# A change to a kernel

A Trainium2 kernel in raw Bass for eight cores. Each change is traced through the code before it is run; then its result is given, and at the end why.

## The inputs

From the reference program:

~~~python
kernel_name = 'mk_seq_postln_d1_jaxref_1024_6555d8'
def setup_inputs(seed: int = 0):
    np.random.seed(seed)
    _w = jnp.asarray
    def _L0_attn_setup():
        import jax, jax.numpy as jnp
        import numpy as np
        B, S, D, H = (2, 2048, 1024, 16)
        HD = D // H
        key = jax.random.key(seed)
        k1, k2, k3 = jax.random.split(key, 3)
        x = jax.random.normal(k1, (B, S, D), dtype=jnp.float32)
        c_attn_kernel = 0.02 * jax.random.normal(k2, (3 * D, D), dtype=jnp.float32)
        c_attn_bias = jnp.zeros((3 * D,), dtype=jnp.float32)
        c_proj_kernel = 0.02 * jax.random.normal(k3, (D, D), dtype=jnp.float32)
        c_proj_bias = jnp.zeros((D,), dtype=jnp.float32)
        return {'hidden_states': x, 'c_attn_kernel': c_attn_kernel, 'c_attn_bias': c_attn_bias, 'c_proj_kernel': c_proj_kernel, 'c_proj_bias': c_proj_bias}
    _L0_attn_in = _L0_attn_setup()
    def _L0_ffn_setup():
        import jax, jax.numpy as jnp
        import numpy as np
        N_EMBD = 1024
        N_STATE = 4096
        key = jax.random.key(seed)
        k_x, k_w1, k_b1, k_w2, k_b2 = jax.random.split(key, 5)
        x = jax.random.normal(k_x, (4, 2048, N_EMBD), dtype=jnp.float32)
        w1 = jax.random.normal(k_w1, (N_EMBD, N_STATE), dtype=jnp.float32) * (1.0 / np.sqrt(N_EMBD))
        b1 = jax.random.normal(k_b1, (N_STATE,), dtype=jnp.float32) * 0.02
        w2 = jax.random.normal(k_w2, (N_STATE, N_EMBD), dtype=jnp.float32) * (1.0 / np.sqrt(N_STATE))
        b2 = jax.random.normal(k_b2, (N_EMBD,), dtype=jnp.float32) * 0.02
        return {'x': x, 'w1': w1, 'b1': b1, 'w2': w2, 'b2': b2}
    _L0_ffn_in = _L0_ffn_setup()
    _d = {
        "L0_attn_hidden_states": _L0_attn_in["hidden_states"],
        "L0_attn_c_attn_kernel": _L0_attn_in["c_attn_kernel"],
        "L0_attn_c_attn_bias": _L0_attn_in["c_attn_bias"],
        "L0_attn_c_proj_kernel": _L0_attn_in["c_proj_kernel"],
        "L0_attn_c_proj_bias": _L0_attn_in["c_proj_bias"],
        "L0_ffn_w1": _L0_ffn_in["w1"],
        "L0_ffn_b1": _L0_ffn_in["b1"],
        "L0_ffn_w2": _L0_ffn_in["w2"],
        "L0_ffn_b2": _L0_ffn_in["b2"],
    }
    _x0 = _d["L0_attn_hidden_states"]
    _d["L0_attn_hidden_states"] = jax.random.normal(jax.random.fold_in(jax.random.key(seed), 1), (8, 4096, 1024), dtype=_x0.dtype)
    del _x0
    return _d
~~~

## The kernel

This version passes the check below. Parts that the changes do not touch are left out, as marked.

~~~python
import numpy as np
import ml_dtypes
from collections import deque
import concourse.bass as bass
import concourse.mybir as mybir
from concourse.bass_utils import run_bass_kernel_spmd
F32 = mybir.dt.float32
BF16 = mybir.dt.bfloat16
AF = mybir.ActivationFunctionType
ALU = mybir.AluOpType
AX = mybir.AxisListType
S = 4096
D = 1024
FF = 4096
NPAIR = 8
NG = 8
QB = 512
NKT = 32
TB = 256
NP = 7
NB = S // TB
EPS = 1e-5
HB = 2 * S + 32 * 260
HALF = 12
REST = 20
HA = 128 * HALF
LATE = 5
# ... lines 28 to 34 left out
UNITS = [(p, g, j) for p, g in BLOCKS for j in range(4 * g + 3)]
NU = len(UNITS)
ROUNDS = 2 * NB
XR = 5
# ... lines 39 to 44 left out
class Plan:
    def __init__(self):
        self.steps = []
        self.count = {}
        self.at = {}
        self.start_of = {}
        self.end_of = {}
        for i, (p, g, j) in enumerate(UNITS):
            if j == 0:
                self.start_of[p, g] = i
            self.end_of[p] = i
        self.late = self.start_of[LATE, 0]
        self.wa_next = 0
# ... lines 58 to 63 stand in the diff
        self.bank_free = [None, None]
        self.bank_next = 0
        self.bank_open = [False, False]
        self.sq_next = 0
# ... lines 68 to 70 left out
        self.wqk_done = {}
        self.wv_done = {}
# ... lines 73 to 84 left out
        self.loaded_at = {}
# ... lines 86 to 89 left out
        self.x2b_free = [None, None]
# ... lines 91 to 95 left out
    def tick(self, sem, *event, by=1):
        self.count[sem] = self.count.get(sem, 0) + by
        self.at[event] = (sem, self.count[sem])
    def step(self, *what):
        self.steps.append(what)
    def load(self, sem, *event):
        self.tick(sem, *event, by=16)
# ... lines 103 to 117 left out
    def bank(self, opens=False):
        i = self.bank_next
        if self.bank_open[i]:
            i = 1 - i
        self.bank_next = 1 - i
        self.bank_open[i] = opens
        return i
# ... lines 125 to 216 left out
    def qk_pairs(self, p, g):
        def part(n):
            def go():
                if n == 0:
                    self.bank_open[0] = self.bank_open[1] = True
                self.step("qkp", p, g, n, tuple(self.bank_free))
                if n == 7:
                    self.tick("bank_full", "qkh", p, g)
                if n == 15:
                    self.tick("bank_full", "qkf", p, g)
                    for qi in range(2):
                        self.tick("bank_out", "qk", p, qi, g)
                        self.bank_free[qi] = ("qk", p, qi, g)
                    for qi in range(2):
                        self.tick("squared", "sq", p, qi, g)
                    self.step("qkp_out", p, g, tuple(self.sq_free))
                    self.wqk_done[p] = ("qkf", p, g)
                    self.bank_open[0] = self.bank_open[1] = False
                    if g == NG - 1 and p + 2 < NPAIR:
                        self.load(f"wqk{p % 2}", "wqk", p + 2)
                        self.step("load_wqk", p + 2)
                    self.ready = self.now + 2
                return n == 7
            return go
        return self.paired(1.0, part)
    def norm_pair(self, p, g):
        def go():
            for qi in range(2):
                self.tick("bank_full", "sum", p, qi, g)
                self.step("sum", p, qi, g, qi, qi, self.bank_free[qi])
                self.sq_free[qi] = ("sum", p, qi, g)
                self.tick("bank_out", "max", p, qi, g)
                self.bank_free[qi] = ("max", p, qi, g)
            self.bound(p, g)
            self.ready = self.now + 2
        self.heads.add(go)
        return [(3.0, go)]
    def v_pairs(self, vp, a):
        def part(n):
            def go():
                if n == 0:
                    self.bank_open[0] = self.bank_open[1] = True
                self.step("vpp", vp, a, n, tuple(self.bank_free))
                if n == 7:
                    self.tick("bank_full", "vh", vp, a)
                if n == 15:
                    self.tick("bank_full", "vf", vp, a)
                    for b in range(2):
                        self.tick("bank_out", "v", vp, a + b)
                        self.bank_free[b] = ("v", vp, a + b)
                    self.wv_done[vp] = ("vf", vp, a)
                    self.bank_open[0] = self.bank_open[1] = False
                    if a == NKT - 2 and vp < 2:
                        self.load(f"wv{vp % 2}", "wv", vp + 2)
                        self.step("load_wv", vp + 2)
                    self.ready = self.now + 1
                return n == 7
            return go
        return self.paired(0.5, part)
    def add(self, steps, need, free):
        self.fill.extend((c, go, need, free) for c, go in steps)
    def defer(self, units, do):
        self.later.append((self.now + units, do))
# ... lines 280 to 283 left out
    def run_fill(self, i, upto=None):
# ... lines 285 to 296 left out
        while self.fill:
            c, go, need, free = self.fill[0]
# ... lines 299 to 333 left out
    def turn(self, k):
# ... lines 335 to 340 left out
        def stored():
            self.load(f"at{k % 4}", "attn", k)
            self.step("store_at", k)
        def there():
            self.turned_g = g
            self.next_at()
# ... lines 347 to 355 stand in the diff
        self.tick("scores", "scores", i)
        self.alternate[1] = True
    def exp(self, i):
# ... lines 359 to 365 left out
    def attention(self):
# ... lines 367 to 373 left out
        self.add(work, start_of[1, 0], 0)
        self.add(tail, start_of[1, 0], 2)
        tail, last_need, free = [], 0, start_of[1, 0]
        for need, (work, nxt) in early:
            if tail:
                self.add(work[:4] + tail, last_need, free)
                self.add(work[4:], need, free)
            else:
                self.add(work, need, free)
# ... lines 383 to 403 stand in the diff
            self.unit_starts(i)
            self.run_halves()
            if i + 1 < NU:
# ... lines 407 to 417 left out
            waiting.append(i)
            hold = 3 if UNITS[waiting[0]][2] == 0 and i + 1 < NU else 2
# ... lines 420 to 438 left out
        while self.turns:
            self.turn(self.turns.popleft()[1])
        self.run_later()
# ... lines 442 to 464 stand in the diff
        after.update({self.end_of[6] + 2 + 9 * c: 6 + c for c in range(3)})
        if i in after:
            self.load_wb(i)
    def load_wa(self, i, gap):
        c = self.wa_next
        if c in (0, 8) or i >= self.wa_at[c - 1] + gap:
            self.wa_next = c + 1
            self.wa_at[c] = i
            self.load(f"wa_{c}", "wa", c)
# ... lines 474 to 479 left out
    def load_x(self, m):
        n, c = divmod(m, 2)
        self.load(f"xr{m % XR}", "xr", n, c)
        self.step("load_x", n, c)
# ... lines 484 to 486 left out
        self.loaded_at[n] = self.now
# ... lines 488 to 493 left out
    def bias(self, n, c):
        self.tick("pooled", "bias", n, c)
        self.step("bias", n, c)
    def norm(self, n, c):
        for what in ("stats", "stats", "mean", "var"):
            self.tick("normed", what, n, c)
        self.tick("pooled", "rstd", n, c)
        self.tick("normed", "shift", n, c)
# ... lines 502 to 518 stand in the diff
        self.step("store", n, c)
        if m + XR < 2 * ROUNDS:
            if self.inside_attention:
                self.defer(5, lambda: self.load_x(m + XR))
            else:
                self.load_x(m + XR)
    def store_x2T(self, n):
        self.load(f"sx{at_place(n)}", "sx", n)
        self.step("store_x2T", n)
    def inside(self):
# ... lines 529 to 543 stand in the diff
        def part(k):
            def go():
                if k == 0:
                    self.bank_open[0] = self.bank_open[1] = True
                self.step("in_proj", n, c, k, tuple(self.bank_free))
                if k == 7:
                    self.tick("bank_full", "projh", n, c)
                if k == 15:
                    self.tick("bank_full", "projf", n, c)
                    for oh in range(2):
                        self.tick("bank_out", "y", n, c, oh)
                        self.bank_free[oh] = ("y", n, c, oh)
                    self.step("in_proj_out", n, c)
                    self.norm1(n, c)
                    self.bank_open[0] = self.bank_open[1] = False
                    self.ready = self.now + 2
                    if c == 1:
                        self.done_at["proj", n] = self.now
                        self.at_free[n] = ("projf", n, 1)
                        self.next_at()
                return k == 7
            return go
        return self.paired(1.0, part)
    def in_turn(self, n):
        out = []
        for c in range(2):
            def go(c=c):
                u = self.bank()
                self.tick("bank_full", "xturned", n, c)
                self.step("xturn", n, c, 4 + u, self.bank_free[u], self.x2t_free.get(n - 1), n - 1)
                self.x2b_free[c] = ("xturned", n, c)
                self.tick("bank_out", "x2T", n, c)
                self.bank_free[u] = ("x2T", n, c)
                if c == 1:
                    self.store_x2T(n)
                self.ready = self.now + 1
            self.heads.add(go)
            out.append((2.0, go))
        return out
    def in_f1(self, n):
        def go():
            for hc in range(HALF):
                self.step("in_f1", n, hc, self.bank_free[hc % 2])
                self.tick("f1_full", "f1", n, hc)
                self.tick("gelu", "gelu", n, hc)
                self.bank_free[hc % 2] = ("gelu", n, hc)
            self.x2t_free[n] = ("f1", n, HALF - 1)
            self.burst = 2
            return True
        self.heads.add(go)
        return [(0.0, go)]
    def in_f2(self, n, c):
        def part(k):
            def go():
                if k == 0:
                    self.bank_open[0] = self.bank_open[1] = True
                self.step("in_f2", n, c, k, tuple(self.bank_free))
                if k == HALF - 1:
                    self.tick("bank_full", "f2h", n, c)
                if k == 2 * HALF - 1:
                    self.tick("bank_full", "f2f", n, c)
                    for oh in range(2):
                        self.tick("bank_out", "acc", n, c, oh)
                        self.bank_free[oh] = ("acc", n, c, oh)
                    self.step("in_f2_out", n, c)
                    self.bank_open[0] = self.bank_open[1] = False
                    self.ready = self.now + 2
                    self.store(n, c)
                    if c == 1:
                        self.bias(n + 2, 0)
                        self.bias(n + 2, 1)
                return k == HALF - 1
            return go
        out = [(1.0, part(k)) for k in range(2 * HALF)]
        self.heads.add(out[0][1])
        return out
# ... lines 620 to 659 left out
        n, hc = BEHIND[ui]
# ... lines 661 to 672 left out
    def finish(self, n):
# ... lines 674 to 682 left out
    def ffn(self):
# ... lines 684 to 690 left out
        for ui, (n, hc) in enumerate(BEHIND):
            last = hidden(n) - 1
# ... lines 693 to 714 left out
            if hc == last:
                steps = self.proj_steps(n + 2) if n + 2 < NB else []
# ... lines 717 to 739 left out
class Queue:
# ... lines 741 to 745 left out
    def wait_ge(self, sem, value):
        if self.passed.get(sem, 0) >= value:
            return
        self.passed[sem] = value
        if not self.on_instruction:
            self.eng.wait_ge(sem, value)
            return
        if self.next and self.next[0] is not sem:
            self.eng.wait_ge(*self.next)
        self.next = (sem, value)
# ... lines 756 to 760 left out
def build_nc():
    nc = bass.Bass("TRN2", target_bir_lowering=False)
    def din(name, shape):
        return nc.dram_tensor(name, shape, F32, kind="ExternalInput").ap()
# ... lines 765 to 768 left out
    wp_d = din("wp", [D, D])
    w1_d = din("w1", [D, FF])
    w2_d = din("w2", [FF, D])
# ... lines 772 to 780 left out
    idb_d = nc.inline_tensor(np.eye(128, dtype=np.float32).astype(ml_dtypes.bfloat16), "idb")
# ... lines 782 to 785 left out
    idb = sb("idb_s", 128, BF16)
# ... lines 787 to 792 left out
    lnst = sb("lnst", 256, F32)
    cexp = sb("cexp", 4, F32)
    rden = sb("rden", 32, F32)
    bvb = sb("bvb", D, F32)
    bigA = sb("xT", 8 * S, BF16)
# ... lines 798 to 800 left out
    bigC = sb("work", 19968, BF16)
# ... lines 802 to 811 left out
    def cut(cols):
        a = bigC[:, c_at[0] : c_at[0] + cols]
# ... lines 814 to 816 left out
    pbuf = [cut(1024) for _ in range(NP)]
    attN = [cut(512) for _ in range(3)]
    attC = [cut(512) for _ in range(4)]
    sq = [cut(512) for _ in range(2)]
    both = c_at[0]
# ... lines 822 to 834 stand in the diff
    w1b += [va[1][:, 2560 * i : 2560 * i + 2560] for i in range(3)]
    w1b += [third[:, 2560 * i : 2560 * i + 2560] for i in range(3)]
    w2b = [bigB[:, 2048 * i : 2048 * i + 2048] for i in range(4)]
# ... lines 838 to 850 stand in the diff
        return PS[:, 512 * i : 512 * i + 512]
    plan = Plan()
    steps = plan.steps
    sems = {name: nc.alloc_semaphore("s_" + name) for name in plan.count}
    def at(*event):
        name, value = plan.at[event]
        return sems[name], value
    t, v, sc, gp, sy = nc.tensor, nc.vector, nc.scalar, nc.gpsimd, nc.sync
    end_values = ("values", NU - 1)
    def rows(n, c):
        return xbuf[(2 * n + c) % XR]
    def tensor_program():
        pe = Queue(t, True)
        def two_tiles(lhs0, rhs0, out0, lhs1, rhs1, out1, start, stop):
            x = t.matmul(out0, lhs0, rhs0, start=start, stop=stop, skip_group_check=True)
            y = t.matmul(out1, lhs1, rhs1, start=start, stop=stop, skip_group_check=True)
            return x, y
# ... lines 868 to 909 left out
        def half(i, swap, first, acc_free):
# ... lines 911 to 920 left out
            for jt, a0, q0 in tiles(g, j):
                for c in range(q0 // 128, 4):
                    for r in range(2):
                        h = r ^ swap
                        o = 130 * NKT * (p % 2) + 130 * jt + 65 * h
                        rows = slice(64 * r, 64 * r + 64)
# ... lines 927 to 933 left out
        for kind, *a in steps:
# ... lines 935 to 960 left out
            elif kind == "v":
                vp, ta, h, u, free = a
                if h == 0:
                    pe.wait_ge(*at(*free))
                    pe.wait_ge(*at("wv", vp))
# ... lines 966 to 971 left out
            elif kind == "qkp":
                p, g, n, free = a
                turned, fc = divmod(n, 8)
# ... lines 975 to 985 left out
                m, last = two_tiles(w[0:64, o0 : o0 + 128], xT[0:64, xs], bank(4 + qi0),
                                    w[64:128, o1 : o1 + 128], xT[64:128, xs], bank(4 + qi1), n == 0, n == 15)
                pe(m)
                if n in (7, 15):
                    last.then_inc(sems["bank_full"], 1)
            elif kind == "vpp":
                vp, ta, n, free = a
                turned, fc = divmod(n, 8)
                if n == 0:
                    pe.wait_ge(*at(*free[0]))
                    pe.wait_ge(*at(*free[1]))
                    pe.wait_ge(*at("wv", vp))
                    pe.wait_ge(*at("x", ta // 4) if ta > 3 else at("x", 0, 6))
                if n == 8:
                    pe.wait_ge(*at("vh", vp, ta))
                u0, u1 = (1, 0) if turned else (0, 1)
# ... lines 1002 to 1004 left out
                m, last = two_tiles(xT[0:64, c0 : c0 + 128], w[0:64, ws], bank(4 + u0)[:, 0:256],
# ... lines 1006 to 1008 left out
                if n in (7, 15):
                    last.then_inc(sems["bank_full"], 1)
            elif kind == "turn":
                k, u, free = a
                pb = bank(4 + u).bitcast(BF16)
                pe.wait_ge(*at("idb"))
# ... lines 1015 to 1019 left out
            elif kind == "between":
                pe.wait_ge(*at(*a[0]))
                pe(t.matmul(bank(4)[:, 0:128], ones, idb, start=True, stop=True))
            elif kind == "in_proj":
                n, c, k, free = a
                turned, f = divmod(k, 8)
                if k == 0:
                    pe.wait_ge(*at("wp"))
                    pe.wait_ge(*at("ar", n))
                    pe.wait_ge(*at(*free[0]))
                    pe.wait_ge(*at(*free[1]))
                if k == 8:
# ... lines 1032 to 1040 stand in the diff
            elif kind == "in_f1":
                n, hc, free = a
                if n == 0 and hc == 0:
                    for f in range(8):
                        pe.wait_ge(*at("wa", f))
                pe.wait_ge(*at("x2T", n, 1))
                pe.wait_ge(*at(*free))
                for f in range(8):
                    m = pe(t.matmul(bank(4 + hc % 2)[:, 0:TB], w1[0][f][:, 128 * hc : 128 * hc + 128], x2T[0][:, f, :],
                                    start=f == 0, stop=f == 7))
                m.then_inc(sems["f1_full"], 1)
# ... lines 1052 to 1059 stand in the diff
                if not turned and c == 0:
                    pe.wait_ge(*at("gelu", n, hc))
                if k == HALF:
# ... lines 1063 to 1069 stand in the diff
                pe(m)
                if k in (HALF - 1, 2 * HALF - 1):
                    last.then_inc(sems["bank_full"], 1)
            elif kind == "proj":
                n, c, oh, k, u, free = a
                if k == 0:
# ... lines 1076 to 1082 stand in the diff
                n, c, u, free, _, _ = a
                pb = bank(u).bitcast(BF16)
                pe.wait_ge(*at(*free))
# ... lines 1086 to 1092 stand in the diff
                n, hc = BEHIND[ui]
                if n == NB and hc == 0:
                    for f in range(8):
                        pe.wait_ge(*at("wb", wb_of[1, f]))
                pe.wait_ge(*at("x2T", n, 1))
                pe.wait_ge(*at(*free))
                for f in range(8):
                    m = pe(t.matmul(bank(4 + ui % 2)[:, 0:TB], w1[n // NB][f][:, 128 * hc : 128 * hc + 128],
                                    x2T[at_place(n)][:, f, :], start=f == 0, stop=f == 7))
                m.then_inc(sems["f1_full"], 1)
            elif kind == "f2":
                ui, = a
                n, hc = BEHIND[ui]
# ... lines 1106 to 1112 stand in the diff
                        pe.wait_ge(*at("exp", NU - 2 + c))
                    elif hc == 0:
                        pe.wait_ge(*at("acc", n - 1, c, oh))
                    m = pe(t.matmul(bank(k), hbuf[ui % 4][:, 128 * c : 128 * c + 128], w[:, 512 * oh : 512 * oh + 512],
                                    start=hc == 0, stop=hc == hidden(n) - 1))
                m.then_inc(sems["f2_done"], 1)
    def scalar_program():
        act = Queue(sc, True)
        for kind, *a in steps:
            if kind == "exp":
# ... lines 1123 to 1129 left out
                act(sc.activation(pb, ps, AF.Exp, bias=cb[:, 8 * p + g : 8 * p + g + 1], scale=0.125)).then_inc(
# ... lines 1131 to 1137 left out
            elif kind == "in_f1":
                n, hc, _ = a
# ... lines 1140 to 1142 left out
                act(sc.activation(h_in[hc], bank(4 + hc % 2)[:, 0:TB], AF.Gelu, bias=b1[:, hc : hc + 1])).then_inc(sems["gelu"], 1)
            elif kind == "f1":
                ui, _ = a
# ... lines 1146 to 1148 left out
                act(sc.activation(hbuf[ui % 4], bank(4 + ui % 2)[:, 0:TB], AF.Gelu, bias=b1[:, row : row + 1])).then_inc(
                    sems["gelu"], 1)
    def vector_program():
        dve = Queue(v, True)
        def set_up():
# ... lines 1154 to 1156 left out
            v.memset(cexp, -0.5).then_inc(sems["set"], 1)
            v.memset(sq[0], 0.0).then_inc(sems["set"], 1)
        def qk_out(p, qi, g, u):
            if g == 0 and p == 0:
                dve.wait_ge(*at("bqk"))
            if p in QK_FROM:
                dve.wait_ge(*at(*plan.q_done[QK_FROM[p]]))
            dve(v.tensor_scalar(qk[qi][p][:, QB * g : QB * g + QB], bank(4 + u),
                                bqk[:, 8 * qi + p : 8 * qi + p + 1], None, ALU.add)).then_inc(sems["bank_out"], 1)
# ... lines 1166 to 1175 left out
        def bound(p, g):
# ... lines 1177 to 1180 left out
            else:
                dve.wait_ge(*at("kmin", p, g - 1))
                dve(v.scalar_tensor_tensor(stat[:, m : m + 1], stat[:, kc : kc + 1], -0.0625, stat[:, m - 1 : m],
                                           ALU.mult, ALU.min)).then_inc(sems["bounds"], 1)
            dve.wait_ge(*at("max", p, 0, g))
            dve.wait_ge(*at("kmin", p, g))
            dve(v.scalar_tensor_tensor(cb[:, 8 * p + g : 8 * p + g + 1], stat[:, qc : qc + 1], -0.0625,
                                       stat[:, m : m + 1], ALU.mult, ALU.add)).then_inc(sems["bounds"], 1)
        def v_out(vp, a, src):
            if vp >= 2:
                dve.wait_ge(*at(*plan.q_done[2 * vp - 3]))
            dve.wait_ge(*at("bv") if vp else at("bv0"))
            dve(v.tensor_tensor(va5[vp % 2][:, a, :, :, 0:64], src.rearrange("p (q h c) -> p q h c", q=2, h=2),
                                bvb[:, 256 * vp : 256 * vp + 256].rearrange("p (q h c) -> p q h c", q=2, h=2),
                                ALU.add)).then_inc(sems["bank_out"], 1)
        def divide(k, i):
# ... lines 1197 to 1202 left out
            if k >= 3:
                dve.wait_ge(*at("turned", k - 3))
            dve.wait_ge(*at("recip", k))
            dve(v.tensor_tensor(attN[n].rearrange("p (q h e) -> p h q e", q=4, h=2), acc[:, :, :, 0:64],
                                r.broadcast_to([128, 2, 4, 64]), ALU.mult)).then_inc(sems["bank_out"], 1)
        def stats(n, c):
            o = 64 * (n // NB) + 32 * c
            y = rows(n, c)
            for h in range(2):
                dve.wait_ge(*at("acc" if n >= NB else "y", n, c, h))
                dve(v.bn_stats(lnst[:, o + 6 * h : o + 6 * h + 6], y[:, 512 * h : 512 * h + 512])).then_inc(
                    sems["normed"], 1)
            dve.wait_ge(*at("stats", n, c))
            dve(v.bn_aggr(lnst[:, o + 12 : o + 14], lnst[:, o : o + 12])).then_inc(sems["normed"], 1)
            dve.wait_ge(*at("mean", n, c))
            dve(v.tensor_scalar_add(lnst[:, o + 14 : o + 15], lnst[:, o + 13 : o + 14], EPS)).then_inc(
                sems["normed"], 1)
        def shift(n, c):
            o = 64 * (n // NB) + 32 * c
            dve.wait_ge(*at("rstd", n, c))
            dve(v.scalar_tensor_tensor(lnst[:, o + 17 : o + 18], lnst[:, o + 12 : o + 13], -1.0,
                                       lnst[:, o + 16 : o + 17], ALU.mult, ALU.mult)).then_inc(sems["normed"], 1)
            dve.wait_ge(*at("shift", n, c))
            return rows(n, c), lnst[:, o + 16 : o + 17], lnst[:, o + 17 : o + 18]
        def proj_out(n, c, oh, u):
            y = rows(n, c)[:, 512 * oh : 512 * oh + 512]
            dve.wait_ge(*at("bias", n, c))
            dve(v.tensor_tensor(y, bank(u), y, ALU.add)).then_inc(sems["bank_out"], 1)
        set_up()
        for kind, *a in steps:
# ... lines 1233 to 1247 left out
            elif kind == "qk" and a[3] == 7:
                p, qi, g, _, u, _ = a
                dve.wait_ge(*at("qkf", p, qi, g))
# ... lines 1251 to 1253 left out
            elif kind == "sum":
                p, qi, g, _, u, _ = a
                norm_max(p, qi, g, 4 + u)
            elif kind == "v" and a[2] == 3:
                vp, ta, _, u, _ = a
                dve.wait_ge(*at("vf", vp, ta))
                v_out(vp, ta, bank(4 + u)[:, 0:256])
            elif kind == "qkp_out":
                p, g, free = a
                dve.wait_ge(*at("qkf", p, g))
# ... lines 1264 to 1267 left out
            elif kind == "vpp" and a[2] == 15:
                vp, ta, _, _ = a
                dve.wait_ge(*at("vf", vp, ta))
# ... lines 1271 to 1285 left out
            elif kind == "turn":
                k, u, _ = a
                if k >= 4:
                    dve.wait_ge(*at("attn", k - 4))
                dve.wait_ge(*at("turned", k))
                dve(v.tensor_copy(attC[k % 4], bank(4 + u).bitcast(BF16)[:, 0:512])).then_inc(sems["bank_out"], 1)
            elif kind == "proj" and a[3] == 7:
                n, c, oh, _, u, _ = a
                dve.wait_ge(*at("projf", n, c, oh))
                proj_out(n, c, oh, u)
            elif kind == "in_proj_out":
                n, c = a
                dve.wait_ge(*at("projf", n, c))
                for oh in range(2):
                    proj_out(n, c, oh, 4 + oh)
            elif kind == "in_f2_out":
                n, c = a
                dve.wait_ge(*at("aff", n, c))
                dve.wait_ge(*at("f2f", n, c))
                for oh in range(2):
# ... lines 1306 to 1321 stand in the diff
                    dve.wait_ge(*at(*x2t_free))
                    dve.wait_ge(*at("sx", n0))
                dve.wait_ge(*at("xturned", n, c))
                dve(v.tensor_copy(x2T[at_place(n)][:, :, 128 * c : 128 * c + 128],
                                  bank(u).bitcast(BF16).rearrange("p (f c) -> p f c", f=8))).then_inc(
                    sems["bank_out"], 1)
            elif kind == "empty":
                n, = a
                dve.wait_ge(*at("f2", n, hidden(n) - 1))
                for c in range(2):
                    dve.wait_ge(*at("aff", n, c) if n < NB else at("b2", n, c))
                    for oh in range(2):
                        y = rows(n, c)[:, 512 * oh : 512 * oh + 512]
                        dve(v.tensor_tensor(y, bank(2 * c + oh), y, ALU.add)).then_inc(sems["f2_out"], 1)
            elif kind == "finish":
                n, = a
                for c in range(2):
                    stats(n, c)
                    y, scale, offset = shift(n, c)
                    dve(v.tensor_scalar(y, y, scale, offset, ALU.mult, ALU.add)).then_inc(sems["normed"], 1)
    def gpsimd_program():
        pool = Queue(gp, False)
        turns = [0]
        def in_turn(instruction):
            turns[0] += 1
            instruction.then_inc(sems["pooled"], 1)
# ... lines 1348 to 1353 stand in the diff
            if f % 4 == 0:
                gp.dma_start(out=wqk0[:, :, 128 * f : 128 * f + 512],
                             in_=wqk0_d[:, :, 128 * f : 128 * f + 512]).then_inc(sems[f"wqk0_{f}"], 16)
            gp.dma_start(out=xTv[:, f : f + 2, 0, :],
                         in_=xb_d[0][:, QB * f : QB * f + 2 * QB].rearrange("p (f c) -> p f c", f=2)).then_inc(
                sems[f"x0_{f}"], 16)
            if f % 4 == 0:
                gp.dma_start(out=wv[0][:, 256 * f : 256 * f + 1024],
                             in_=wv_d[0][:, 256 * f : 256 * f + 1024]).then_inc(sems[f"wv0_{f}"], 16)
        gp.dma_start(out=wqk[1], in_=wqk_d[1]).then_inc(sems["wqk1"], 16)
        for g in range(1, NG):
            gp.dma_start(out=xTv[:, :, g, :], in_=xb_d[g].rearrange("p (f c) -> p f c", f=8)).then_inc(
                sems[f"x{g}"], 16)
        gp.dma_start(out=wv[1], in_=wv_d[1]).then_inc(sems["wv1"], 16)
        for kind, *a in steps:
            if kind == "load_wqk":
                p, = a
                pool.wait_ge(*at(*plan.wqk_done[p - 2]))
                gp.dma_start(out=wqk[p % 2], in_=wqk_d[p]).then_inc(sems[f"wqk{p % 2}"], 16)
            elif kind == "load_wv":
                vp, = a
# ... lines 1375 to 1400 stand in the diff
                    pool.wait_ge(*at(*plan.q_done[5]))
                if c == 6:
                    pool.wait_ge(*at(*plan.q_done[6]))
                if c == 9:
                    pool.wait_ge(*at(*end_values))
                if c == 17:
                    pool.wait_ge(*at("turned", len(BLOCKS) - 1))
                if when[0] is None:
# ... lines 1409 to 1412 left out
                if which == 1:
                    gp.dma_start(out=w1b[k], in_=w1_d[128 * k : 128 * k + 128, HA:FF]).then_inc(sems[f"wb_{c}"], 16)
                else:
                    r = HA + 256 * k
                    gp.dma_start(out=w2b[k].rearrange("p (k c) -> p k c", k=2),
                                 in_=w2_d[r : r + 256, :].rearrange("(k p) c -> p k c", p=128)).then_inc(
                        sems[f"wb_{c}"], 16)
            elif kind == "bias" or kind == "add_b2":
                n = a[0]
                for c in (range(2) if kind == "add_b2" else (a[1],)):
                    pool.wait_ge(*at("xr", n, c))
# ... lines 1424 to 1437 stand in the diff
            r = TB * (n % NB) + 128 * c
            return dram[r : r + 128, :]
        def load_x(n, c):
            m = 2 * n + c
            if m >= XR:
                sp.wait_ge(*at("st", *divmod(m - XR, 2)))
            elif m == 0:
                sp.wait_ge(*at(*plan.q_done[LATE - 1]))
            if n >= NB:
                sp.wait_ge(*at("st", n - NB, c))
            sy.dma_start(out=xbuf[m % XR], in_=half(x_d if n < NB else y_d, n, c)).then_inc(sems[f"xr{m % XR}"], 16)
        def load_at(n, free):
            if n == INSIDE + 1:
                sp.wait_ge(*at(*end_values))
            if n == 0:
                sp.wait_ge(*at(*plan.wqk_done[NPAIR - 1]))
                sp.wait_ge(*at(*plan.wv_done[3]))
# ... lines 1455 to 1459 left out
            sy.dma_start(out=atb[at_place(n)], in_=attn_d[:, :, TB * n : TB * n + TB]).then_inc(
                sems[f"ar{at_place(n)}"], 16)
        def store(n, c):
            for oh in range(2):
                sp.wait_ge(*at("acc", n, c, oh))
            m = 2 * n + c
            sy.dma_start(out=half(y_d, n, c), in_=xbuf[m % XR]).then_inc(sems[f"st{m % XR}"], 16)
        def finish(n):
            for c in range(2):
                m = 2 * n + c
                sp.wait_ge(*at("out", n, c))
                sy.dma_start(out=half(out_d, n, c), in_=xbuf[m % XR]).then_inc(sems[f"st{m % XR}"], 16)
# ... lines 1472 to 1476 left out
        sy.dma_start(out=idb, in_=idb_d.ap()).then_inc(sems["idb"], 16)
# ... lines 1478 to 1480 left out
        for kind, *a in steps:
# ... lines 1482 to 1489 left out
            elif kind == "load_b2":
                sp.wait_ge(*at("bias", NB - 1, 1))
# ... lines 1492 to 1496 left out
            elif kind == "load_x2T":
# ... lines 1498 to 1501 left out
                sp.wait_ge(*at("sx", n - NB))
                sy.dma_start(out=x2T[at_place(n)], in_=x2t_d[n - NB].rearrange("p (f c) -> p f c", f=8)).then_inc(
# ... lines 1504 to 1506 left out
            elif kind == "store_x2T":
                n, = a
                for c in range(2):
                    sp.wait_ge(*at("x2T", n, c))
                sy.dma_start(out=x2t_d[n].rearrange("p (f c) -> p f c", f=8), in_=x2T[at_place(n)]).then_inc(
# ... lines 1512 to 1514 left out
        for m in range(XR):
            sp.wait_ge(sems[f"st{m}"], plan.count[f"st{m}"])
    with nc.Block() as blk:
        @blk.tensor
        def _(eng):
            tensor_program()
        @blk.scalar
        def _(eng):
            scalar_program()
        @blk.vector
        def _(eng):
            vector_program()
        @blk.gpsimd
        def _(eng):
            gpsimd_program()
        @blk.sync
        def _(eng):
# ... lines 1532 to 1553 left out
        maps.append(dict(shared, x=c(x[i]), xb=xb))
# ... lines 1555 to 1561 left out
~~~

## The check

Each version is built for the chip and then run in the instruction-level simulator with its race detector on. The run must end, and the outputs must be finite and agree with the reference within bounds. A version can fail by a data race, a semaphore race, a deadlock, NaN or inf, wrong values, a read of memory that it has not written, or a refusal by the build. The simulator fills memory that was never written with NaN and refuses most reads of bytes that still belong to an earlier tile.

## Change 1, to the kernel above

~~~diff
--- before.py
+++ after.py
@@ -58,6 +58,7 @@
         self.wa_at = {}
         self.wb_next = 0
         self.through = False
+        self.at_wp = []
         self.later = []
         self.inside_attention = True
         self.begun = None
@@ -347,9 +348,9 @@
         if p < LATE:
             stored()
         else:
-            self.defer(2, stored)
+            self.defer(5, stored)
         if p == NPAIR - 1:
-            self.defer(5, there)
+            self.defer(8, there)
     def scores(self, i):
         assert i < NP or ("values", i - NP) in self.at
         self.step("scores", i, self.slot_free.get(i))
@@ -383,21 +384,32 @@
             tail, last_need = nxt, need
         self.add(tail, last_need, 0)
         later = []
+        def need_of(p, g):
+            if p < LATE - 1:
+                return start_of[p, g]
+            if p == LATE - 1:
+                return start_of[p, 0] - 12 + 2 * g
+            return min(start_of[p, g], self.late - (110, 60, 6)[p - LATE] + 5 * g)
         for p, g in BLOCKS:
             if p > 1 or g > 3:
-                need = start_of[p, g]
-                if p == LATE - 1:
-                    need = start_of[p, 0] - 12 + 2 * g
-                elif p >= LATE:
-                    need = min(need, self.late - (110, 60, 6)[p - LATE] + 5 * g)
-                later.append((need, self.qk_pairs(p, g) + self.norm_pair(p, g),
+                later.append((need_of(p, g), 0, self.qk_pairs(p, g), self.norm_pair(p, g),
                               self.end_of[QK_FROM[p]] + 4 if p in QK_FROM else 0))
-                if p % 2 == 0:
-                    vs = [x for a in range(4 * g, 4 * g + 4, 2) for x in self.v_pairs(p // 2, a)]
-                    need = need + 4 * g if p < LATE else min(need, self.late - 7 + 5 * g)
-                    later.append((need, vs, self.end_of[p - 3] + 4 if p > 3 else 0))
-        for need, steps, free in sorted(later, key=lambda x: x[0]):
+        for vp in range(4):
+            for m in range(0 if vp else 8, 16):
+                g = m // 2
+                need = {0: start_of[0, g], 1: start_of[2, g],
+                        2: need_of(3 + m // 8, m % 8), 3: need_of(6 + m // 8, m % 8)}[vp]
+                later.append((need, 1 + m, self.v_pairs(vp, 2 * m), [], self.end_of[2 * vp - 3] + 4 if vp > 1 else 0))
+        norm = []
+        for need, _, steps, after, free in sorted(later, key=lambda x: x[:2]):
+            if after:
+                self.add(norm, need, 0)
+                norm = []
             self.add(steps, need, free)
+            if norm:
+                self.add(norm, need, 0)
+            norm = after
+        self.add(norm, start_of[NPAIR - 1, NG - 1], 0)
         waiting = deque()
         for i, (p, g, j) in enumerate(UNITS):
             self.run_later(i)
@@ -442,23 +454,26 @@
         self.inside_attention = False
     def unit_starts(self, i):
         qkf, vf = ("qkf", NPAIR - 1, NG - 1), ("vf", 3, NKT - 2)
-        if self.wa_next < 8 and ("qkf", NPAIR - 1, 2) in self.at and ("vf", 3, 10) in self.at:
+        if "wp" not in self.at_wp and ("qkf", NPAIR - 1, 1) in self.at and ("vf", 3, 6) in self.at:
+            self.at_wp.append("wp")
+            self.load("wp", "wp")
+            self.step("load_wp")
+        if self.wa_next < 8 and ("qkf", NPAIR - 1, 4) in self.at and ("vf", 3, 18) in self.at:
             self.load_wa(i, 3)
-        if not self.through and qkf in self.at and vf in self.at and self.wa_next >= 8:
+        if not self.through and qkf in self.at and vf in self.at:
             self.through = True
-            self.load("wp", "wp")
-            self.step("load_wp", i)
             self.load("bp", "bp")
             self.step("load_bp")
+        if i == self.late + 2:
+            for m in range(XR):
+                self.load_x(m)
         if self.through and self.begun is None and i >= self.late + 2:
             self.begun = i
-            for m in range(XR):
-                self.load_x(m)
             self.inside()
             self.next_at()
-        if self.through and 8 <= self.wa_next < 8 + HALF // 2 and self.begun is not None:
+        if self.through and 8 <= self.wa_next < 16 and self.begun is not None:
             self.load_wa(i, 4)
-        if self.begun is not None and i == self.begun + 8:
+        if self.begun is not None and i == self.begun + 5:
             for m in range(4):
                 self.bias(*divmod(m, 2))
         after = {self.end_of[5] + 2 + 5 * c: c for c in range(6)}
@@ -502,17 +517,9 @@
     def norm1(self, n, c):
         for what in ("stats", "stats", "mean", "var"):
             self.tick("normed", what, n, c)
-        self.tick("pooled", "rstd", n, c)
-        self.step("norm1", n, c)
-        def apply():
-            self.tick("normed", "shift", n, c)
-            self.tick("normed", "x2b", n, c)
-            self.tick("normed", "aff", n, c)
-            self.step("norm1_apply", n, c, self.x2b_free[c])
-        if self.inside_attention:
-            self.defer(2, apply)
-        else:
-            apply()
+        for what in ("rstd", "x2b", "aff"):
+            self.tick("pooled", what, n, c)
+        self.step("norm1", n, c, self.x2b_free[c])
     def store(self, n, c):
         m = 2 * n + c
         self.load(f"st{m % XR}", "st", n, c)
@@ -529,15 +536,15 @@
         need = NU + 2
         def proj(n):
             for c in range(2):
-                self.add(self.in_proj(n, c), need, lambda i: max(self.loaded_at.get(n, NU) + 8, self.begun + 10))
+                self.add(self.in_proj(n, c), need, lambda i: max(self.loaded_at.get(n, NU) + 8, self.begun + 8))
         def turn(n):
             self.add(self.in_turn(n), need, lambda i: self.done_at["proj", n] + 6)
         proj(0)
         turn(0)
         for n in range(INSIDE):
-            self.add(self.in_f1(n), need, lambda i: self.wa_at.get(7, NU) + 8)
+            self.add(self.in_f1(n), need, lambda i: self.wa_at.get(7, NU) + 5)
             proj(n + 1)
-            self.add(self.in_f2(n, 0), need, lambda i: self.wa_at.get(7 + HALF // 2, NU) + 8)
+            self.add(self.in_f2(n, 0), need, lambda i: self.wa_at.get(15, NU) + 4)
             turn(n + 1)
             self.add(self.in_f2(n, 1), need, 0)
     def in_proj(self, n, c):
@@ -822,13 +829,14 @@
     wqk = [cut(2048) for _ in range(2)]
     wv = [cut(2048) for _ in range(2)]
     xTf = bigA.rearrange("p (f c) -> p f c", f=8)
-    w1a = [bigA[:, S * f : S * f + HA] for f in range(8)]
-    w2a = [bigA[:, S * c + HA : S * c + HA + 2048] for c in range(HALF // 2)]
-    x2b = bigA[:, S * 6 + HA : S * 6 + HA + 2048]
-    h_in = [bigA[:, S * 7 + HA + TB * i : S * 7 + HA + TB * i + TB] for i in range(8)]
+    wpT = xTf[:, :, 0:1024]
+    w1a = [xTf[:, f, 1024 : 1024 + HA] for f in range(8)]
+    w2a = [bigC[:, both + 1024 * k : both + 1024 * k + 1024] for k in range(8)]
+    w2a += [xTf[:, k, 3072:4096] for k in range(HALF - 8)]
+    x2b = [xTf[:, 4 + c, 3072:4096] for c in range(2)]
+    h_in = [xTf[:, 6 + i // 4, 3072 + TB * (i % 4) : 3072 + TB * (i % 4) + TB] for i in range(8)]
     hbuf = [sq[i // 2][:, TB * (i % 2) : TB * (i % 2) + TB] for i in range(4)]
     h_in += hbuf
-    wpT = bigC[:, both : both + 8192]
     xbuf = [bigB[:, HB + 2048 * i : HB + 2048 * i + 2048].bitcast(F32) for i in range(4)]
     xbuf.append(va[0][:, 0:2048].bitcast(F32))
     w1b = [va[0][:, 2048 + 2560 * i : 4608 + 2560 * i] for i in range(2)]
@@ -838,13 +846,13 @@
     w2b += [fourth[:, 2048 * i : 2048 * i + 2048] for i in range(4)]
     w2b += [bigC[:, 0:2048], bigC[:, 6144:8192]]
     w1 = [w1a, w1b]
-    w2 = [w2a, w2b]
+    w2 = [w2a, [w2b[k // 2][:, 1024 * (k % 2) : 1024 * (k % 2) + 1024] for k in range(REST)]]
     wb_order = [(2, c) for c in range(4)] + [(1, f) for f in (0, 1, 5, 6, 7)]
     wb_order += [(1, f) for f in (2, 3, 4)] + [(2, c) for c in range(4, 10)]
     wb_of = {x: i for i, x in enumerate(wb_order)}
-    x2T = [xTf[:, :, HA + 2048 : HA + 2048 + TB],
+    x2T = [xTf[:, :, 1024 + HA : 1024 + HA + TB],
            bigC[:, 2048:4096].rearrange("p (f c) -> p f c", f=8)]
-    atb = [xTf[:, :, HA + 2048 + TB : HA + 2048 + 2 * TB],
+    atb = [xTf[:, :, 1024 + HA + TB : 1024 + HA + 2 * TB],
            bigC[:, 4096:6144].rearrange("p (f c) -> p f c", f=8)]
     PS = nc.alloc_psum_tensor("ps", [128, 4096], F32).ap()
     def bank(i):
@@ -1032,9 +1040,9 @@
                     pe.wait_ge(*at("projh", n, c))
                 u0, u1 = (1, 0) if turned else (0, 1)
                 ts = slice(128 * c, 128 * c + 128)
-                w0, w1_ = 1024 * f + 512 * u0, 1024 * f + 512 * u1
-                m, last = two_tiles(atb[0][0:64, f, ts], wpT[0:64, w0 : w0 + 512], bank(4 + u0),
-                                    atb[0][64:128, f, ts], wpT[64:128, w1_ : w1_ + 512], bank(4 + u1), k == 0, k == 15)
+                w0, w1_ = 512 * u0, 512 * u1
+                m, last = two_tiles(atb[0][0:64, f, ts], wpT[0:64, f, w0 : w0 + 512], bank(4 + u0),
+                                    atb[0][64:128, f, ts], wpT[64:128, f, w1_ : w1_ + 512], bank(4 + u1), k == 0, k == 15)
                 pe(m)
                 if k in (7, 15):
                     last.then_inc(sems["bank_full"], 1)
@@ -1052,8 +1060,8 @@
             elif kind == "in_f2":
                 n, c, k, free = a
                 turned, hc = divmod(k, HALF)
-                if n == 0 and c == 0 and not turned and hc % 2 == 0:
-                    pe.wait_ge(*at("wa", 8 + hc // 2))
+                if n == 0 and c == 0 and not turned:
+                    pe.wait_ge(*at("wa", 8 + (hc // 2 if hc < 8 else hc - 4)))
                 if k == 0:
                     pe.wait_ge(*at(*free[0]))
                     pe.wait_ge(*at(*free[1]))
@@ -1063,7 +1071,7 @@
                     pe.wait_ge(*at("f2h", n, c))
                 u0, u1 = (1, 0) if turned else (0, 1)
                 hs = slice(128 * c, 128 * c + 128)
-                w = w2[0][hc // 2][:, 1024 * (hc % 2) : 1024 * (hc % 2) + 1024]
+                w = w2[0][hc]
                 m, last = two_tiles(h_in[hc][0:64, hs], w[0:64, 512 * u0 : 512 * u0 + 512], bank(4 + u0),
                                     h_in[hc][64:128, hs], w[64:128, 512 * u1 : 512 * u1 + 512], bank(4 + u1),
                                     k == 0, k == 2 * HALF - 1)
@@ -1076,7 +1084,7 @@
                     pe.wait_ge(*at(*free))
                     pe.wait_ge(*at("ar", n))
                 m = pe(t.matmul(bank(u), atb[at_place(n)][:, k, 128 * c : 128 * c + 128],
-                                wpT[:, 1024 * k + 512 * oh : 1024 * k + 512 * oh + 512], start=k == 0, stop=k == 7))
+                                wpT[:, k, 512 * oh : 512 * oh + 512], start=k == 0, stop=k == 7))
                 if k == 7:
                     m.then_inc(sems["bank_full"], 1)
             elif kind == "xturn":
@@ -1086,7 +1094,7 @@
                 pe.wait_ge(*at("x2b", n, c))
                 for f in range(8):
                     m = pe(t.transpose(pb[:, 128 * f : 128 * f + 128],
-                                       x2b[:, 1024 * c + 128 * f : 1024 * c + 128 * f + 128], idb))
+                                       x2b[c][:, 128 * f : 128 * f + 128], idb))
                 m.then_inc(sems["bank_full"], 1)
             elif kind == "f1":
                 ui, free = a
@@ -1106,7 +1114,7 @@
                 if n == NB and hc % 2 == 0:
                     pe.wait_ge(*at("wb", wb_of[2, hc // 2]))
                 pe.wait_ge(*at("gelu", n, hc))
-                w = w2[n // NB][hc // 2][:, 1024 * (hc % 2) : 1024 * (hc % 2) + 1024]
+                w = w2[n // NB][hc]
                 for k in range(4):
                     c, oh = divmod(k, 2)
                     if ui == 0:
@@ -1306,16 +1314,7 @@
                     y = rows(n, c)[:, 512 * oh : 512 * oh + 512]
                     dve(v.tensor_tensor(y, bank(4 + oh), y, ALU.add)).then_inc(sems["bank_out"], 1)
             elif kind == "norm1":
-                stats(*a)
-            elif kind == "norm1_apply":
-                n, c, x2b_free = a
-                y, scale, offset = shift(n, c)
-                if x2b_free:
-                    dve.wait_ge(*at(*x2b_free))
-                dve(v.tensor_scalar(x2b[:, 1024 * c : 1024 * c + 1024], y, scale, offset, ALU.mult, ALU.add)).then_inc(
-                    sems["normed"], 1)
-                dve.wait_ge(*at("x2b", n, c))
-                dve(v.tensor_scalar(y, y, scale, offset, ALU.mult, ALU.add)).then_inc(sems["normed"], 1)
+                stats(*a[:2])
             elif kind == "xturn":
                 n, c, u, _, x2t_free, n0 = a
                 if x2t_free:
@@ -1348,6 +1347,12 @@
         def last_done():
             if turns[0]:
                 pool.wait_ge(sems["pooled"], turns[0])
+        def rstd(n, c):
+            o = 64 * (n // NB) + 32 * c
+            pool.wait_ge(*at("cexp"))
+            pool.wait_ge(*at("var", n, c))
+            last_done()
+            in_turn(gp.tensor_tensor(lnst[:, o + 16 : o + 17], lnst[:, o + 14 : o + 15], cexp[:, 0:1], ALU.pow))
         wqk0 = wqk[0].rearrange("p (i c) -> p i c", i=2)
         wqk0_d = wqk_d[0].rearrange("p (i c) -> p i c", i=2)
         for f in range(0, 8, 2):
@@ -1375,26 +1380,28 @@
                 pool.wait_ge(*at(*plan.wv_done[vp - 2]))
                 gp.dma_start(out=wv[vp % 2], in_=wv_d[vp]).then_inc(sems[f"wv{vp % 2}"], 16)
             elif kind == "load_wp":
-                pool.wait_ge(*at(*plan.wqk_done[NPAIR - 1]))
-                pool.wait_ge(*at(*plan.wv_done[3]))
-                gp.dma_start(out=wpT.rearrange("p (k c) -> p k c", k=8),
-                             in_=wp_d.rearrange("(k p) c -> p k c", p=128)).then_inc(sems["wp"], 16)
+                pool.wait_ge(*at("qkf", NPAIR - 1, 1))
+                pool.wait_ge(*at("vf", 3, 6))
+                gp.dma_start(out=wpT, in_=wp_d.rearrange("(k p) c -> p k c", p=128)).then_inc(sems["wp"], 16)
             elif kind == "load_wa":
                 c, i = a
                 if c == 0:
-                    pool.wait_ge(*at("qkf", NPAIR - 1, 2))
-                    pool.wait_ge(*at("vf", 3, 10))
+                    pool.wait_ge(*at("qkf", NPAIR - 1, 4))
+                    pool.wait_ge(*at("vf", 3, 18))
                 if c == 8:
                     pool.wait_ge(*at(*plan.wqk_done[NPAIR - 1]))
                     pool.wait_ge(*at(*plan.wv_done[3]))
                 pool.wait_ge(*at("scores", i))
                 if c < 8:
                     gp.dma_start(out=w1a[c], in_=w1_d[128 * c : 128 * c + 128, 0:HA]).then_inc(sems[f"wa_{c}"], 16)
-                else:
-                    r = 256 * (c - 8)
-                    gp.dma_start(out=w2a[c - 8].rearrange("p (k c) -> p k c", k=2),
+                elif c < 12:
+                    r, o = 256 * (c - 8), both + 2048 * (c - 8)
+                    gp.dma_start(out=bigC[:, o : o + 2048].rearrange("p (k c) -> p k c", k=2),
                                  in_=w2_d[r : r + 256, :].rearrange("(k p) c -> p k c", p=128)).then_inc(
                         sems[f"wa_{c}"], 16)
+                else:
+                    r = 128 * (c - 4)
+                    gp.dma_start(out=w2a[c - 4], in_=w2_d[r : r + 128, :]).then_inc(sems[f"wa_{c}"], 16)
             elif kind == "load_wb":
                 c, *when = a
                 if c == 0:
@@ -1424,14 +1431,21 @@
                     pool.wait_ge(*at("bp" if kind == "bias" else "b2"))
                     last_done()
                     in_turn(gp.tensor_tensor(rows(n, c), rows(n, c), bvb, ALU.add))
-            elif kind == "norm1" or kind == "finish":
-                n = a[0]
-                for c in (range(2) if kind == "finish" else (a[1],)):
-                    o = 64 * (n // NB) + 32 * c
-                    pool.wait_ge(*at("cexp"))
-                    pool.wait_ge(*at("var", n, c))
-                    last_done()
-                    in_turn(gp.tensor_tensor(lnst[:, o + 16 : o + 17], lnst[:, o + 14 : o + 15], cexp[:, 0:1], ALU.pow))
+            elif kind == "norm1":
+                n, c, x2b_free = a
+                rstd(n, c)
+                o, y = 32 * c, rows(n, c)
+                if x2b_free:
+                    pool.wait_ge(*at(*x2b_free))
+                last_done()
+                in_turn(gp.tensor_scalar(x2b[c], y, lnst[:, o + 12 : o + 13], lnst[:, o + 16 : o + 17],
+                                         ALU.subtract, ALU.mult))
+                last_done()
+                in_turn(gp.tensor_scalar(y, y, lnst[:, o + 12 : o + 13], lnst[:, o + 16 : o + 17],
+                                         ALU.subtract, ALU.mult))
+            elif kind == "finish":
+                for c in range(2):
+                    rstd(a[0], c)
     def sync_program():
         sp = Queue(sy, False)
         def half(dram, n, c):
~~~

### Trace

1. The hunks, in order.
- `at_wp` list; the defers of `stored` and `there` become 5 and 8.
- `need_of`; norms are queued after the following v item; v work is split per vp and m.
- `unit_starts`: wp, wa, x and bias loads are timed anew; wa now runs 0..15.
- `norm1` ticks rstd, x2b and aff on `pooled`, where shift, x2b and aff were on `normed`.
- `inside` delays change.
- Layout: `wpT`, `w1a`, `w2a`, `x2b`, `h_in`, `x2T`, `atb`.
- PE indexing follows the layout; wa waits in `in_f2`.
- DVE `norm1` does only `stats`; `norm1_apply` is gone.
- Pool gets `rstd` and two `tensor_scalar` per half-tile; Pool loads of wp and wa are changed.

2. Does wp overwrite x columns still in use? `wpT = xTf[:, :, 0:1024]` holds tokens 0..1023. The load waits `qkf,7,1` (tokens through 1023) and `vf,3,6` (tiles 6 and 7, through token 1023). Earlier pairs sort earlier by `need_of`: p=5 from late-110, p=6 from late-60, p=7 from late-6, and PE matmuls complete in order. The two waits cover exactly the overwritten span.

3. `w1a` covers columns 1024..2559. The wait at c == 0 is `qkf,7,4` (5·512 = 2560 tokens) and `vf,3,18` (tiles through 19, also 2560). Exact again.

4. `w2a[0..7]` takes 8·1024 = 8192 columns from `both`, which is the two wqk and two wv buffers (4·2048). `if c == 8` waits `wqk_done[7]` and `wv_done[3]`. Chunks 12..15 go to `xTf[:, 0..3, 3072:4096]` under the same waits. Readers: hc=0,1 wait wa 8; hc=7 waits 11; hc=8 waits 8+4 = 12; hc=11 waits 15. Each is loaded under that name; rows 128·(c-4) for c=12 start at 1024 = 128·8. Correct.

5. Column overlaps: x2T 2560..2815, atb 2816..3071, x2b in f=4,5 and h_in in f=6,7 from 3072. `w2a[8..11]` uses f=0..3. They are disjoint. Writes of x2b follow y(0,c), whose matmul waits `ar`, whose load waits the end of qk and v work.

6. Does `sq` survive the delayed norm? A new qk item first does `self.add(norm, need, 0)`, so each norm precedes the next `qk_pairs`. For pair 2, the order is qk(2,g), v m=2g, norm, v m=2g+1. A norm still left over would be added after the loop. For p=1, norm(1,g) takes the next qk item's deadline; whether that can trail the block's first exp depends on omitted `run_fill` and `BLOCKS` lines. Nothing printed settles this, so no fault is claimed.

7. `w2b` regrouping: index hc//2 with offset 1024·(hc%2), REST = 20 entries; hc=19 reaches `w2b[9]`. Unchanged data.

8. New Pool operands are SBUF: y fp32, `[128,1]` scalars in lnst, bf16 output. Pool has no PSUM operand here. Count: rstd, x2b, aff, three ticks and three `in_turn`. DVE `stats` gives four increments, matching stats, stats, mean, var. (y - mean)·rstd agrees with the old affine.

9. Waits around the new Pool reads. rstd waits `var,n,c`, which on `normed` also covers mean. `last_done` orders x2b after rstd and aff after x2b. x2b's overwrite waits `x2b_free[c]`. PE `xturn` waits `x2b`; `in_f2_out` waits `aff`. True dependences are covered.

10. What guards the reuse of lnst? `o = 64 * (n // NB) + 32 * c` is the same for n=0 and n=1. Previously the readers of lnst[o+12] in the apply were DVE instructions, issued on the engine that rewrites it, through `shift`. Now Pool's aff(n,c) reads lnst[o+12], while DVE's `bn_aggr` of (n+1,c) writes lnst[o+12:o+14]. A cross-engine wait is needed.

11. Case c=0, n=0 to 1. Fill order is proj(0), turn(0), f1(0), proj(1), f2(0,0). Before stats(1,0), DVE's xturn copy waits `xturned,0,1`, which follows x2b(0,1). Pool's `last_done` puts aff(0,0) before rstd(0,1) and so before x2b(0,1). Closed.

12. Case c=1, n=0 to 1: columns 44 and 45. Pool's last instruction there is aff(0,1), after x2b(0,1). `xturned,0,1` proves x2b(0,1) done, but not aff(0,1), which may still be reading lnst[44]. DVE then reaches `in_proj_out` (1,0), (1,1) and stats(1,1). Its waits are `projf`, `bias,1,1`, `y`, `stats`, `mean`. Does `bias,1,1` come later on Pool? The four first biases are stepped at begun+5, while proj(0) is free only from begun+8, so bias(1,1) precedes norm1(0,1) and carries a smaller `pooled` value. No order there.

13. Other routes. PE `in_proj` (1,c) waits wp, ar 1 and the free banks; f1(0) waits x2T and wa 0..7, issued earlier. wa 8..15 are awaited only in `in_f2`, after proj(1). DVE's wait `aff,0,1` sits in in_f2_out(0,1), after proj(1). Lines of `load_at` and `divide` are partly omitted, but the printed parts name no Pool completion after x2b(0,1). The Trainium skill states engines run independently and meet only through semaphores, so distance in time orders nothing.

14. Middle trip, n=1 to 2: `self.bias(n + 2, ...)` is stepped after f2(0,1), behind norm1(1,1) on Pool. `proj_out(2,0)` waits `bias,2,0`, and `last_done` makes that imply aff(1,1). Closed; only the first trip is open. The removed DVE `norm1_apply` step took away the same-engine order, which nothing printed replaces there.

15. Weighing: layout, load waits and counts hold. The removed DVE `norm1_apply` step took away DVE's own wait on `shift` behind the read of the mean, which nothing printed replaces there. The open access is aff(0,1) on Pool reading the mean in lnst[44] against `bn_aggr` (1,1) on DVE writing it, with no printed wait between. The values would likely be right on the simulated schedule, yet a race detector should report the unordered pair. The forecast is a data race.

Verdict before the run: it fails with a data race (chance of passing: 23 in 100).

### Result

The version failed with a data race.

~~~text
RaceCondition: Single-core race (core 0)
WRITE(lnst) without proper synchronization with prior op READ(lnst) which is Pool instruction #54, but this WRITE is only synchronized with Pool instructions through #53.
Prior Instruction I-35411 :  PL TensorScalarPtr out=[dt.float32@qkv_set+9280:[[16512, 128], [1, 1024]]] in=[dt.float32@qkv_set+9280:[[16512, 128], [1, 1024]], dt.float32@lnst_set+44:[[256, 128], [1, 1]], dt.float32@lnst_set+48:[[256, 128], [1, 1]]] op0=AluOpType.subtract reverse0=False op1=AluOpType.mult reverse1=False apply_transpose=False is_tensor_scalar_addr=False is_scalar_tensor_tensor=False is_tensor_tensor_scan=False negate_second_output=False  update:S[s_pooled]++1
Current Instruction I-34555 : DVE BNStatsAggregate wait:S[s_normed]>=14 out=[dt.float32@lnst_set+44:[[256, 128], [1, 2]]] in=[dt.float32@lnst_set+32:[[256, 128], [1, 12]]]  update:S[s_normed]++1
~~~

## Trying a fix

Steps 10 and 12 of the trace found this fault. Pool's second `tensor_scalar`, `#54`, reads `lnst_set+44` for `aff` (0,1), and DVE's `BNStatsAggregate` rewrites that column synchronized only through `#53`. Before `bn_aggr`, `stats` must wait for the previous token block's `aff` of the same `c`.

~~~diff
--- before.py
+++ after.py
@@ -1221,4 +1221,6 @@
                 dve(v.bn_stats(lnst[:, o + 6 * h : o + 6 * h + 6], y[:, 512 * h : 512 * h + 512])).then_inc(
                     sems["normed"], 1)
+            if 0 < n < NB:
+                dve.wait_ge(*at("aff", n - 1, c))
             dve.wait_ge(*at("stats", n, c))
             dve(v.bn_aggr(lnst[:, o + 12 : o + 14], lnst[:, o : o + 12])).then_inc(sems["normed"], 1)
~~~

The wait covers the mean read by both Pool operations and the variance read before them, for either `c` and every block below `NB`. For `finish`, DVE still reads the mean itself after `rstd`. The awaited `aff` belongs to an earlier `norm1` step, so a cycle is unlikely, and no count or address changes. The main risk is a second fault hidden behind the stop, in the moved weight buffers or the later blocks, where some lines are left out. Chance of passing: 83 in 100.

The patched version passed the check.

The pass confirms that `bn_aggr` now follows the Pool reader named in the report; the patched version was not run on a chip. The patch cures the fault and keeps the whole change. It gives up the overlap of DVE's `bn_aggr` (1,1) with Pool's `aff` (0,1). By steps 11 and 14, c = 0 at n = 1 and block 2 were ordered already, so the wait adds nothing there. No other printed place needs mending.

## Why change 1 failed

The rule, from the message and the code: the overwrite of a reused slot must be ordered, by its own wait or by a chain of waits, after its last reader on another engine. In the earlier kernel the reads of the mean were DVE instructions, in `shift`, issued on the engine that rewrites the slot. The Trainium skill's architecture overview calls unsynchronised access by independent engines a real hazard, so the result on a chip could be wrong too; it was not run there.

The trace in hindsight. Step 12 decided it, and the message bears it out. Step 13's "issued earlier" for wa 0..7 rested partly on left-out lines; the message settles that this route gives no order after the reader, since DVE was synchronised only up to the instruction before the reader. Step 6's doubt about the late norm also rested on left-out lines; the patched version keeps those lines, so its simulator pass closes it there. Step 14's argument through `bias(n + 2, ...)` shows why the added wait matters at the first reuse and not at block 2.

To carry over. When a change moves the last reader of a reused scratch slot to another engine, find the wait that puts the next round's overwrite after that last reader, and check the first reuse apart from the steady state. A wait that proves the instruction just before the reader is not enough.
